# Renaming of the helper `alone`'s parameter and of its semaphores across the project, attend and ffn phases

A Trainium2 kernel in raw Bass, reviewed for correctness before it was run.

## The reference

~~~python
import numpy as np
import jax
import jax.numpy as jnp
def _softmax(x, axis=-1):
    return jax.nn.softmax(x, axis=axis)
def _gelu(x):
    return jax.nn.gelu(x, approximate=True)
def _silu(x):
    return jax.nn.silu(x)
def _sigmoid(x):
    return jax.nn.sigmoid(x)
def _layernorm(x, axis=-1, eps=1e-05):
    m = jnp.mean(x, axis=axis, keepdims=True)
    v = jnp.var(x, axis=axis, keepdims=True)
    return (x - m) / jnp.sqrt(v + eps)
def _scatter_add(tgt, idx, src, axis=0):
    return tgt.at[idx].add(src)
def _segment_sum(src, seg, n):
    return jax.ops.segment_sum(src, seg, n)
kernel_name = 'mk_adaln_d1_jaxref_r4_270ce2'
def setup_inputs(seed: int=0):
    np.random.seed(seed)
    _w = jnp.asarray
    def _L0_attn_setup():
        import jax, jax.numpy as jnp
        import numpy as np
        DIM_MODEL = 256
        NUM_HEADS = 16
        B, T = (4, 256)
        def rel_sinusoidal_enc(seq_len, dim_model):
            pos = jnp.concatenate([jnp.arange(seq_len - 1, 0, -1, dtype=jnp.float32), jnp.arange(0, -seq_len, -1, dtype=jnp.float32)])
            inv_freq = 1.0 / 10000.0 ** (2.0 * jnp.arange(dim_model // 2, dtype=jnp.float32) / dim_model)
            angles = pos[:, None] * inv_freq[None, :]
            enc = jnp.stack([jnp.sin(angles), jnp.cos(angles)], axis=-1)
            return enc.reshape(2 * seq_len - 1, dim_model)
        def rel_to_abs(s):
            b, h, l1, l2 = s.shape
            s = jnp.pad(s, ((0, 0), (0, 0), (0, 0), (0, 1)))
            s = s.reshape(b, h, l1 * (l2 + 1))
            s = jnp.pad(s, ((0, 0), (0, 0), (0, l2 - l1)))
            s = s.reshape(b, h, 1 + l1, l2)
            return s[:, :, :l1, l1 - 1:]
        key = jax.random.key(seed)
        ks = jax.random.split(key, 6)
        D = DIM_MODEL
        scale = 1.0 / np.sqrt(D)
        return {'x': jax.random.normal(ks[0], (B, T, D), dtype=jnp.float32), 'Wq': jax.random.normal(ks[1], (D, D), dtype=jnp.float32) * scale, 'bq': jnp.zeros((D,), dtype=jnp.float32), 'Wk': jax.random.normal(ks[2], (D, D), dtype=jnp.float32) * scale, 'bk': jnp.zeros((D,), dtype=jnp.float32), 'Wv': jax.random.normal(ks[3], (D, D), dtype=jnp.float32) * scale, 'bv': jnp.zeros((D,), dtype=jnp.float32), 'Wpos': jax.random.normal(ks[4], (D, D), dtype=jnp.float32) * scale, 'bpos': jnp.zeros((D,), dtype=jnp.float32), 'Wo': jax.random.normal(ks[5], (D, D), dtype=jnp.float32) * scale, 'bo': jnp.zeros((D,), dtype=jnp.float32)}
    _L0_attn_in = _L0_attn_setup()
    def _L0_ffn_setup():
        import jax, jax.numpy as jnp
        import numpy as np
        IN_F, OUT_F, BLOCK, NBLK = (256, 1024, 64, 16)
        TOPK = NBLK // 4
        key = jax.random.key(seed)
        ks = jax.random.split(key, 7)
        s = 1.0 / np.sqrt(IN_F)
        s2 = 1.0 / np.sqrt(OUT_F)
        return {'x': jax.random.normal(ks[0], (4, 1024, IN_F), jnp.float32), 'router_w': jax.random.uniform(ks[1], (NBLK, IN_F), jnp.float32, -s, s), 'router_b': jax.random.uniform(ks[2], (NBLK,), jnp.float32, -s, s), 'w1': jax.random.uniform(ks[3], (OUT_F, IN_F), jnp.float32, -s, s), 'b1': jax.random.uniform(ks[4], (OUT_F,), jnp.float32, -s, s), 'w2': jax.random.uniform(ks[5], (IN_F, OUT_F), jnp.float32, -s2, s2), 'b2': jax.random.uniform(ks[6], (IN_F,), jnp.float32, -s2, s2)}
    _L0_ffn_in = _L0_ffn_setup()
    _L0_c = _w((lambda *s: np.random.randn(*s).astype(np.float32) * 0.05)(16, 256))
    _L0_wmod = _w((lambda *s: np.random.randn(*s).astype(np.float32) * 0.05)(256, 6 * 256) * 256 ** (-0.5))
    _d = {'L0_attn_x': _L0_attn_in['x'], 'L0_attn_Wq': _L0_attn_in['Wq'], 'L0_attn_bq': _L0_attn_in['bq'], 'L0_attn_Wk': _L0_attn_in['Wk'], 'L0_attn_bk': _L0_attn_in['bk'], 'L0_attn_Wv': _L0_attn_in['Wv'], 'L0_attn_bv': _L0_attn_in['bv'], 'L0_attn_Wpos': _L0_attn_in['Wpos'], 'L0_attn_bpos': _L0_attn_in['bpos'], 'L0_attn_Wo': _L0_attn_in['Wo'], 'L0_attn_bo': _L0_attn_in['bo'], 'L0_ffn_router_w': _L0_ffn_in['router_w'], 'L0_ffn_router_b': _L0_ffn_in['router_b'], 'L0_ffn_w1': _L0_ffn_in['w1'], 'L0_ffn_b1': _L0_ffn_in['b1'], 'L0_ffn_w2': _L0_ffn_in['w2'], 'L0_ffn_b2': _L0_ffn_in['b2'], 'L0_c': _L0_c, 'L0_wmod': _L0_wmod}
    _x0 = _d['L0_attn_x']
    _d['L0_attn_x'] = jax.random.normal(jax.random.fold_in(jax.random.key(seed), 1), (16, 512, 256), dtype=_x0.dtype)
    del _x0
    return _d
def reference(L0_attn_x, L0_attn_Wq, L0_attn_bq, L0_attn_Wk, L0_attn_bk, L0_attn_Wv, L0_attn_bv, L0_attn_Wpos, L0_attn_bpos, L0_attn_Wo, L0_attn_bo, L0_ffn_router_w, L0_ffn_router_b, L0_ffn_w1, L0_ffn_b1, L0_ffn_w2, L0_ffn_b2, L0_c, L0_wmod):
    def _L0_attn_ref(x, Wq, bq, Wk, bk, Wv, bv, Wpos, bpos, Wo, bo):
        import jax, jax.numpy as jnp
        import numpy as np
        DIM_MODEL = 256
        NUM_HEADS = 16
        B, T = (4, 256)
        def rel_sinusoidal_enc(seq_len, dim_model):
            pos = jnp.concatenate([jnp.arange(seq_len - 1, 0, -1, dtype=jnp.float32), jnp.arange(0, -seq_len, -1, dtype=jnp.float32)])
            inv_freq = 1.0 / 10000.0 ** (2.0 * jnp.arange(dim_model // 2, dtype=jnp.float32) / dim_model)
            angles = pos[:, None] * inv_freq[None, :]
            enc = jnp.stack([jnp.sin(angles), jnp.cos(angles)], axis=-1)
            return enc.reshape(2 * seq_len - 1, dim_model)
        def rel_to_abs(s):
            b, h, l1, l2 = s.shape
            s = jnp.pad(s, ((0, 0), (0, 0), (0, 0), (0, 1)))
            s = s.reshape(b, h, l1 * (l2 + 1))
            s = jnp.pad(s, ((0, 0), (0, 0), (0, l2 - l1)))
            s = s.reshape(b, h, 1 + l1, l2)
            return s[:, :, :l1, l1 - 1:]
        Bsz, Tlen, D = x.shape
        H = NUM_HEADS
        dh = D // H
        Q = (x @ Wq + bq).reshape(Bsz, Tlen, H, dh).transpose(0, 2, 1, 3)
        K = (x @ Wk + bk).reshape(Bsz, Tlen, H, dh).transpose(0, 2, 1, 3)
        V = (x @ Wv + bv).reshape(Bsz, Tlen, H, dh).transpose(0, 2, 1, 3)
        Epos = rel_sinusoidal_enc(Tlen, D) @ Wpos + bpos
        E = Epos.reshape(2 * Tlen - 1, H, dh)
        scores_K = jnp.einsum('bhqd,bhkd->bhqk', Q, K)
        scores_E = rel_to_abs(jnp.einsum('bhqd,rhd->bhqr', Q, E))
        att = jax.nn.softmax((scores_K + scores_E) / np.sqrt(dh), axis=-1)
        O = jnp.einsum('bhqk,bhkd->bhqd', att, V)
        O = O.transpose(0, 2, 1, 3).reshape(Bsz, Tlen, D)
        return O @ Wo + bo
    def _L0_ffn_ref(x, router_w, router_b, w1, b1, w2, b2):
        import jax, jax.numpy as jnp
        import numpy as np
        IN_F, OUT_F, BLOCK, NBLK = (256, 1024, 64, 16)
        TOPK = NBLK // 4
        x_shape = x.shape
        xf = x.reshape(-1, IN_F)
        n = xf.shape[0]
        prob = jax.nn.softmax(xf @ router_w.T + router_b, axis=-1)
        _, idx = jax.lax.top_k(prob, TOPK)
        mask = jnp.zeros((n, NBLK), bool).at[jnp.arange(n)[:, None], idx].set(True)
        w1b = w1.reshape(NBLK, BLOCK, IN_F)
        b1b = b1.reshape(NBLK, BLOCK)
        h = jnp.einsum('nd,ibd->nib', xf, w1b) + b1b
        h = jnp.where(mask[:, :, None], h, jnp.zeros((), h.dtype))
        h = jax.nn.relu(h)
        w2b = w2.reshape(IN_F, NBLK, BLOCK)
        y = jnp.einsum('nib,dib->nd', jnp.where(mask[:, :, None], h, 0.0), w2b) + b2
        return y.reshape(x_shape)
    x = L0_attn_x
    mod = (_silu(L0_c) @ L0_wmod).reshape(L0_c.shape[0], 6, 1, -1)
    sa, ca, ga, sb, cb, gb = (mod[:, 0], mod[:, 1], mod[:, 2], mod[:, 3], mod[:, 4], mod[:, 5])
    ga = (2 * (ga >= 0) - 1) * jnp.maximum(jnp.abs(ga), 0.25)
    gb = (2 * (gb >= 0) - 1) * jnp.maximum(jnp.abs(gb), 0.25)
    h = _layernorm(x, axis=-1) * (1 + ca) + sa
    x = x + ga * _L0_attn_ref(h, L0_attn_Wq, L0_attn_bq, L0_attn_Wk, L0_attn_bk, L0_attn_Wv, L0_attn_bv, L0_attn_Wpos, L0_attn_bpos, L0_attn_Wo, L0_attn_bo)
    h = _layernorm(x, axis=-1) * (1 + cb) + sb
    x = x + gb * _L0_ffn_ref(h, L0_ffn_router_w, L0_ffn_router_b, L0_ffn_w1, L0_ffn_b1, L0_ffn_w2, L0_ffn_b2)
    return x
_drawn_inputs = setup_inputs
def setup_inputs(seed=0):
    import zlib
    import numpy as np
    out = dict(_drawn_inputs(seed))
    spreads = {'L0_attn_bq': (0.0, 0.8),
     'L0_attn_bk': (0.0, 2.0),
     'L0_attn_bv': (0.0, 0.311),
     'L0_attn_bpos': (0.0, 2.0),
     'L0_attn_bo': (0.0, 0.324)}
    factors = {'L0_attn_Wpos': 4.97, 'L0_ffn_router_b': 23.069, 'L0_ffn_b1': 33.615, 'L0_ffn_b2': 8.0}
    for name, (base, spread) in spreads.items():
        noise = np.random.default_rng([zlib.crc32(name.encode()), seed]).standard_normal(out[name].shape)
        drawn = base * np.exp(spread * noise) if base else spread * noise
        out[name] = jnp.asarray(drawn.astype(out[name].dtype))
    for name, factor in factors.items():
        out[name] = (out[name] * factor).astype(out[name].dtype)
    return out
~~~

## The kernel before

This version passed the check below.

Parts that the change does not touch are left out, as marked.

~~~python
import numpy as np
import concourse.bass as bass
from concourse import mybir
f32 = mybir.dt.float32
f16 = mybir.dt.float16
bf16 = mybir.dt.bfloat16
ALU = mybir.AluOpType
ACT = mybir.ActivationFunctionType
AX = mybir.AxisListType
P = 128
B, T, D, H = 16, 512, 256, 16
DH = D // H
F = 1024
NBLK, TOPK = 16, 4
KD = D // P
NT = T // P
FT = F // P
R, S = 8, 64
G, BG = 4, 4
EW = T + S - 1
RW = 2 * T
WS = 16.0
W2S = 64.0
SOFT = 1.0 / (WS * WS * DH ** 0.5)
EPS = 1e-5
OFF = float(2 ** 60)
SA, CA, GA, SB, CB, GB = range(6)
def split_weight(dve, chain, hi, lo, full, scale):
    chain(dve.tensor_scalar(full, full, scale, None, ALU.mult))
    chain(dve.tensor_copy(hi, full))
    return chain(dve.tensor_tensor(lo, full, hi, ALU.subtract))
def alone(eng, turnstile):
    eng.sem_inc(turnstile, 1)
class Chain:
    def __init__(self, eng, sem, base=0):
        self.eng, self.sem, self.base, self.n = eng, sem, base, 0
    def __call__(self, ins):
        self.n += 1
        ins.then_inc(self.sem, 1)
        self.eng.wait_ge(self.sem, self.base + self.n)
        return ins
def project(nc, io, scr, keep, sb, pb, sem):
    v_all, mods, ident = keep["v_all"], keep["mods"], keep["ident"]
    x_in = sb("x_in", [P, 2, NT, D], f32)
    stats = sb("stats", [P, 2, NT, 6], f32)
    mv = sb("mv", [P, 2, NT, 2], f32)
    vare = sb("vare", [P, 2, NT], f32)
    rstd = sb("rstd", [P, 2, NT], f32)
    xn = sb("xn", [P, 2, NT, D], f32)
    h_full = sb("h_full", [P, 2, KD, T], f32)
    h_hi = sb("h_hi", [P, 2, KD, T], f16)
    h_lo = sb("h_lo", [P, 2, KD, T], f16)
    w_full = sb("w_full", [P, KD, 3 * D], f32)
    w_hi = sb("w_hi", [P, KD, 3 * D], f16)
    w_lo = sb("w_lo", [P, KD, 3 * D], f16)
    wpos = sb("wpos", [P, KD, D], f32)
    enc = sb("enc", [P, KD, RW], f32)
    bias = sb("bias", [P, 3, KD], f32)
# ... lines 59 to 78 left out
    half_set = sem("half_set")
    e_neg = sem("e_neg")
    silu_ready = sem("silu_ready")
    mods_ps = sem("mods_ps")
    rows_ready = sem("rows_ready")
    w_ready = sem("w_ready")
    stats_ready = sem("stats_ready")
    aggr_ready = sem("aggr_ready")
    vare_ready = sem("vare_ready")
    rstd_ready = sem("rstd_ready")
    xn_ready = sem("xn_ready")
    t_ready = sem("t_ready")
    h_ready = sem("h_ready")
    hi_ready = sem("hi_ready")
    lo_ready = sem("lo_ready")
    qk_ready = sem("qk_ready")
    qkhi_ready = sem("qkhi_ready")
    qklo_ready = sem("qklo_ready")
    v_ready = sem("v_ready")
    v_stored = sem("v_stored")
    e_ready = sem("e_ready")
    ehi_ready = sem("ehi_ready")
    elo_ready = sem("elo_ready")
    out_done = [sem("out_done0"), sem("out_done1")]
    misc_done = sem("misc_done")
    turnstile = sem("turnstile")
    NCONST = 14
    OUTS = 12
    last = B - 1
    with nc.Block() as block:
        @block.sync
        def _(sp):
            x4 = io["x"].rearrange("b (t p) d -> b p t d", p=P)
            def load_x(b, par):
                sp.dma_start(x_in[:, par], x4[b]).then_inc(x_loaded[par], 16)
            def store_qk(b, par):
                sp.wait_ge(qklo_ready, 2 * KD * (b + 1))
                for hl, src in enumerate((qk_hi, qk_lo)):
                    for k in range(KD):
                        rng = slice(k * P, (k + 1) * P)
                        q, kk = src[:, par, k], src[:, par, KD + k]
                        sp.dma_start(scr["q_split"][hl, :, rng, b, :].rearrange("r p s -> p r s"),
                                     q.rearrange("p (r s) -> p r s", r=R)).then_inc(out_done[par], 16)
                        sp.dma_start(scr["q"][hl, rng, b, :], q).then_inc(out_done[par], 16)
                        sp.dma_start(scr["k"][hl, rng, b, :], kk).then_inc(out_done[par], 16)
            load_x(0, 0)
            load_x(1, 1)
            with sp.Fori(0, B // 2 - 1) as bb:
                for par in (0, 1):
                    b = bb * 2 + par
                    sp.wait_ge(xn_ready, b + 1)
# ... lines 130 to 142 left out
        def _(act):
# ... lines 144 to 178 left out
            for par in (0, 1):
                act.sem_inc(out_done[par], 16 * OUTS)
            for n in range(2 * KD):
                act.wait_ge(e_ready, n + 1)
# ... lines 183 to 192 left out
        @block.gpsimd
        def _(pool):
            nc.gpsimd.memset(half[:, :], -0.5).then_inc(half_set, 1)
            pool.wait_ge(half_set, 1)
            def rsqrt(b, par):
                pool.wait_ge(vare_ready, b + 1)
                nc.gpsimd.tensor_tensor(rstd[:, par], vare[:, par], half[:, :], ALU.pow).then_inc(rstd_ready, 1)
            def low(b, par):
                pool.wait_ge(hi_ready, b + 1)
                nc.gpsimd.tensor_tensor(h_lo[:, par], h_full[:, par], h_hi[:, par], ALU.subtract)\
                    .then_inc(lo_ready, 1)
            rsqrt(0, 0)
            low(0, 0)
            with pool.Fori(0, B // 2 - 1) as bb:
                for par in (0, 1):
                    rsqrt(bb * 2 + par + 1, 1 - par)
# ... lines 209 to 212 left out
        def _(dve):
# ... lines 214 to 225 left out
            for m in (CA, CB):
                own(nc.vector.tensor_scalar(mods[:, KD * m:KD * m + KD, :], mods[:, KD * m:KD * m + KD, :],
                                            1.0, None, ALU.add))
            own(nc.vector.tensor_copy(g_row[:, :, :], v_ps[0:B, 0]))
            own(nc.vector.tensor_scalar(g_sign[:, :, :], g_row[:, :, :], 0.0, 2.0, ALU.is_ge, ALU.mult))
            own(nc.vector.tensor_scalar(g_sign[:, :, :], g_sign[:, :, :], -1.0, None, ALU.add))
            own(nc.vector.tensor_tensor(g_row[:, :, :], g_row[:, :, :], g_sign[:, :, :], ALU.mult))
            own(nc.vector.tensor_scalar(g_row[:, :, :], g_row[:, :, :], 0.25, None, ALU.max))
            own(nc.vector.tensor_tensor(g_row[:, :, :], g_row[:, :, :], g_sign[:, :, :], ALU.mult))
            own(nc.vector.tensor_scalar(rows[:, 0], g_row[:, 0], 1.0 / WS, None, ALU.mult))
            own(nc.vector.tensor_tensor(rows[:, 1], g_row[:, 0], bob2[:, 0], ALU.mult))
            own(nc.vector.tensor_scalar(rows[:, 2], g_row[:, 1], 1.0 / W2S, None, ALU.mult))
            nc.vector.tensor_tensor(rows[:, 3], g_row[:, 1], bob2[:, 1], ALU.mult).then_inc(rows_ready, 1)
            for n in range(2 * KD):
                dve.wait_ge(ehi_ready, n + 1)
                nc.vector.scalar_tensor_tensor(out=e_lo[:, n // 2, (n % 2) * T:(n % 2) * T + T], in0=qk_ps[:, n],
                                               scalar=bias[:, 2, n // 2:n // 2 + 1],
                                               in1=e_hi[:, n // 2, (n % 2) * T:(n % 2) * T + T],
                                               op0=ALU.add, op1=ALU.subtract).then_inc(elo_ready, 1)
            def norm(i, par):
                b = 2 * i + par
                dve.wait_ge(x_loaded[par], 16 * i + 16)
                for t in range(NT):
                    nc.vector.bn_stats(stats[:, par, t], x_in[:, par, t]).then_inc(stats_ready, 1)
                dve.wait_ge(stats_ready, NT * (b + 1))
                alone(dve, turnstile)
                for t in range(NT):
                    nc.vector.bn_aggr(mv[:, par, t], stats[:, par, t]).then_inc(aggr_ready, 1)
                dve.wait_ge(aggr_ready, NT * (b + 1))
                nc.vector.tensor_scalar(vare[:, par], mv[:, par, :, 1], EPS, None, ALU.add).then_inc(vare_ready, 1)
                dve.wait_ge(rstd_ready, b + 1)
                for t in range(NT):
                    last_ = nc.vector.tensor_scalar(xn[:, par, t], x_in[:, par, t], mv[:, par, t, 0:1],
                                                    rstd[:, par, t:t + 1], ALU.subtract, ALU.mult)
                last_.then_inc(xn_ready, 1)
            def high(b, par):
                dve.wait_ge(h_ready, b + 1)
                nc.vector.tensor_copy(h_hi[:, par], h_full[:, par]).then_inc(hi_ready, 1)
            def qk_low(b, par):
                for m in range(2 * KD):
                    dve.wait_ge(qkhi_ready, 2 * KD * b + m + 1)
                    nc.vector.scalar_tensor_tensor(out=qk_lo[:, par, m], in0=qk_ps[:, m],
                                                   scalar=bias[:, m // KD, m % KD:m % KD + 1],
                                                   in1=qk_hi[:, par, m], op0=ALU.add, op1=ALU.subtract)\
                        .then_inc(qklo_ready, 1)
            norm(0, 0)
            high(0, 0)
            norm(0, 1)
            with dve.Fori(0, B // 2 - 1) as bb:
                for par in (0, 1):
                    b = bb * 2 + par
# ... lines 277 to 351 left out
def attend(nc, io, scr, keep, sb, pb, sem):
    v_all, ident = keep["v_all"], keep["ident"]
    NS = 4
    CH = 16
    NCH = S // CH
# ... lines 357 to 362 left out
    stat_k = sb("stat_k", [P, NS, G, BG, R], f16)
    stat_e = sb("stat_e", [P, NS, 2, B, R], f16)
    neg_max = sb("neg_max", [P, NS], f32)
    shift = sb("shift", [P, NS], f32)
    probs = sb("probs", [P, NS, T], f32)
    probs_t = [sb(f"probs_t{i}", [P, NT, B * R, CH], f32) for i in (0, 1)]
    v_head = sb("v_head", [P, B * NT, 2 * DH], f32)
    o_acc = sb("o_acc", [P, G, R, S], f32)
    s_ps = pb("s_ps", [P, NS, T], f32)
    t_ps = pb("t_ps2", [P, 2, T], f32)
    o_ps = pb("o_ps", [P, G, P], f32)
    masks_in = sem("masks_in")
    head_in = [sem("head_in0"), sem("head_in1")]
    zeroed = sem("zeroed")
    stat_ready = sem("stat_ready")
    s_ready = sem("s_ready")
    neg_ready = sem("neg_ready")
    shift_ready = sem("shift_ready")
    exp_done = sem("exp_done")
    t_ready = [sem("t_ready0"), sem("t_ready1")]
    t_out = [sem("t_out0"), sem("t_out1")]
    v_ready = sem("v_ready2")
    pv_done = sem("pv_done")
    o_ready = sem("o_ready")
    o_stored = sem("o_stored")
    turnstile_pe, turnstile_pool = sem("turnstile_pe"), sem("turnstile_pool")
    LOADS = 2 * G + 4 * G + 2 + R
    HC = CH // 2
    LAST = H * NCH
    with nc.Block() as block:
        @block.sync
        def _(sp):
            sp.dma_start(mask_b[:, :, :], io["mask_b"]).then_inc(masks_in, 16)
            sp.dma_start(mask_r[:, :], io["mask_r"]).then_inc(masks_in, 16)
            def load_head(h, hp):
                rows = bass.ds(h * DH, DH)
                def inc(dst, src):
                    sp.dma_start(dst, src).then_inc(head_in[hp], 16)
                for hl in (0, 1):
                    inc(q_shift[hp][:, hl],
                        scr["q_split"][hl, :, rows, :, :].rearrange("r d b s -> r d (b s)"))
                    for g in range(G):
                        src = scr["q"][hl, rows, g * BG:(g + 1) * BG, :].rearrange("d b i -> b d i")
                        inc(q_rep[hp][64 * hl:64 * hl + 64, g], src)
                        src = scr["k"][hl, rows, g * BG:(g + 1) * BG, :].rearrange("d b i -> b d i")
                        for twice in (0, 1):
                            inc(k_rep[hp][64 * twice:64 * twice + 64, g, hl], src)
                for r in range(R):
                    at = T - S - S * r
                    inc(e_shift[hp][DH * r:DH * r + DH, :, 0:EW],
                        scr["e"][:, rows, at:at + EW].rearrange("l d y -> d l y"))
# ... lines 414 to 424 left out
                    sp.wait_ge(s_ready, S * (h + 1) + NS)
                    load_head(h + 2, hp)
            for h in (H - 2, H - 1, H):
                sp.wait_ge(o_ready, NCH * h + 2)
                store_out(h)
            sp.wait_ge(o_stored, 16 * G * (H + 1))
        @block.gpsimd
        def _(pool):
            nc.gpsimd.memset(probs_t[1][:, :, :, :], 0.0).then_inc(zeroed, 1)
            nc.gpsimd.memset(o_acc[:, :, :, :], 0.0).then_inc(zeroed, 1)
            pool.sem_inc(s_ready, NS)
            pool.wait_ge(masks_in, 32)
            def stage(hh, hp, step, n, u):
                pool.wait_ge(s_ready, n + 1)
                q = q_rep[hp].rearrange("p g (r s) -> p g r s", r=R)[:, :, :, bass.ds(step, 1)]
                q = q.rearrange("p g r s -> p g (r s)").unsqueeze(2).to_broadcast([P, G, BG, R])
                m = mask_b[:, :, :].unsqueeze(1).to_broadcast([P, G, BG, R])
                nc.gpsimd.tensor_tensor(stat_k[:, u], q, m, ALU.mult).then_inc(stat_ready, 1)
                q = q_shift[hp][:, :, :, bass.ds(step, 1)].rearrange("p l b s -> p (l b) s")
                m = mask_r[:, :].unsqueeze(1).to_broadcast([P, 2 * B, R])
                nc.gpsimd.tensor_tensor(stat_e[:, u].rearrange("p l b r -> p (l b) r"),
                                        q.to_broadcast([P, 2 * B, R]), m, ALU.mult).then_inc(stat_ready, 1)
            with pool.Fori(0, H // 2) as hh:
                for hp in (0, 1):
                    pool.wait_ge(head_in[hp], 16 * LOADS * (hh + 1))
                    alone(pool, turnstile_pool)
                    with pool.Fori(0, S // NS) as k:
                        for u in range(NS):
                            stage(hh, hp, NS * k + u, hh * (2 * S) + (S * hp + u) + k * NS, u)
        @block.scalar
        def _(act):
            act.sem_inc(exp_done, NS)
            act.sem_inc(t_out[0], HC)
            act.sem_inc(o_ready, 1)
            act.wait_ge(zeroed, 2)
            def exp(n, u):
                act.wait_ge(shift_ready, n + 1)
                nc.scalar.activation(probs[:, u], s_ps[:, u], ACT.Exp, bias=shift[:, u:u + 1], scale=SOFT)\
                    .then_inc(exp_done, 1)
            def out_even(m, cp, q):
                act.wait_ge(t_ready[0], m + 1)
                nc.scalar.copy(probs_t[cp][:, :, :, bass.ds(q, 1)].rearrange("p j c q -> p j (c q)"),
                               t_ps[:, 0].rearrange("p (j c) -> p j c", j=NT)).then_inc(t_out[0], 1)
            def out_pv(step, at):
                act.wait_ge(pv_done, step + 1)
                nc.scalar.copy(o_acc[:, :, :, bass.ds(at, CH)],
                               o_ps[:, :, :].rearrange("p g (r s) -> p g r s", r=R)).then_inc(o_ready, 1)
            with act.Fori(0, H // 2) as hh:
                for hp in (0, 1):
                    with act.Fori(0, NCH // 2) as cc:
                        for cp in (0, 1):
# ... lines 476 to 493 left out
        def _(dve):
            dve.sem_inc(t_out[1], HC)
            nc.vector.memset(v_head[:, :, :], WS).then_inc(v_ready, 1)
            def row_max(n, u):
# ... lines 498 to 530 left out
        def _(pe):
# ... lines 532 to 541 left out
                last_.then_inc(s_ready, 1)
            def turn(n, m, u):
                par = u % 2
                pe.wait_ge(exp_done, n + (NS + 1))
                pe.wait_ge(t_out[par], m + HC)
                for j in range(NT):
                    last_ = nc.tensor.transpose(t_ps[:, par, j * P:(j + 1) * P], probs[:, u, j * P:(j + 1) * P],
                                                ident[:, :])
                last_.then_inc(t_ready[par], 1)
            def values(step, buf, copies):
                for par in (0, 1):
                    pe.wait_ge(t_out[par], step * HC + HC)
                pe.wait_ge(v_ready, copies)
                pe.wait_ge(o_ready, step + 1)
                for g in range(G):
                    for j in range(NT):
                        for b in range(BG):
                            bb = g * BG + b
                            last_ = nc.tensor.matmul(o_ps[32 * b:32 * b + 32, g], v_head[:, bb * NT + j],
                                                     probs_t[buf][:, j, bb * R:(bb + 1) * R, :],
                                                     start=(j == 0), stop=(j == NT - 1), skip_group_check=True)
                last_.then_inc(pv_done, 1)
            with pe.Fori(0, H // 2) as hh:
                for hp in (0, 1):
                    pe.wait_ge(head_in[hp], 16 * LOADS * (hh + 1))
                    alone(pe, turnstile_pe)
                    with pe.Fori(0, NCH // 2) as cc:
                        for cp in (0, 1):
                            chunk = hh * (2 * NCH) + (NCH * hp + cp) + cc * 2
                            at = cc * (-2 * CH) + (S - 1 - CH * cp)
                            def steps(k, first):
                                n, m = chunk * CH + k * NS, chunk * HC + k * 2
                                scores(hp, n, at + k * -NS, 0)
                                if not first:
                                    turn(n - 1, m - 1, 3)
                                scores(hp, n + 1, at + k * -NS - 1, 1)
                                scores(hp, n + 2, at + k * -NS - 2, 2)
                                turn(n, m, 0)
                                scores(hp, n + 3, at + k * -NS - 3, 3)
                                turn(n + 1, m, 1)
                                turn(n + 2, m + 1, 2)
                            steps(0, True)
                            with pe.Fori(1, CH // NS) as k:
                                steps(k, False)
                            values(chunk, 1 - cp, hh * NCH + (hp * (NCH // 2) + 1 + cp) + cc)
                            turn(chunk * CH + (CH - 1), chunk * HC + (HC - 1), 3)
            values(LAST, 1, LAST // 2 + 1)
def ffn(nc, io, scr, keep, sb, pb, sem, out):
    mods, ident, bv = keep["mods"], keep["ident"], keep["bv"]
    NR = 4
    w_full = sb("w_full3", [P, 2 * F], f32)
# ... lines 593 to 615 left out
    rstd = sb("rstd3", [P, NT], f32)
    h_full = sb("h_full3", [P, KD, T], f32)
    h_hi, h_lo = sb("h_hi3", [P, KD, T], f16), sb("h_lo3", [P, KD, T], f16)
    lg = sb("lg", [P, 3, NT, NBLK], f32)
    red = sb("red", [P, 4, NT], f32)
    top8 = sb("top8", [P, NT, 8], f32)
    above = sb("above", [P, NT, NBLK], f32)
    run_a = sb("run_a", [P, NT, 2 * NBLK], f32)
    run_b = sb("run_b", [P, NT, 2 * NBLK], f32)
    tie = sb("tie", [P, NT, NBLK], f32)
    keep_m = sb("keep_m", [P, NT, NBLK], f32)
    off = sb("off", [P, NT, NBLK], bf16)
    off_t = sb("off_t", [NBLK, T], bf16)
    r_full = sb("r_full", [P, NR, T], f32)
    r_hi, r_lo = sb("r_hi", [P, FT, T], f16), sb("r_lo", [P, FT, T], f16)
    y = sb("y", [P, 2, NT, D], f32)
    a_ps = pb("a_ps", [P, 2 * T], f32)
    l_ps = pb("l_ps", [P, NT, NBLK], f32)
    m_ps = pb("m_ps", [NBLK, T], bf16)
    r_ps = pb("r_ps", [P, 2, T], f32)
    f_ps = pb("f_ps", [P, NT, D], f32)
    names = ("sums_in", "sums_out", "inv_ready", "w_in0", "w_in1", "w_in2", "w_in3", "small_in", "w_split", "own",
             "half_set", "pv_scaled", "ohi_ready", "olo_ready", "xbo_ready", "wo_ready", "x2_ready", "stats_ready",
             "vare_ready", "rstd_ready", "xb2_ready", "xn_ready", "t_ready", "h_ready", "hi_ready", "lo_ready",
             "lg_ready", "le_in", "le_out", "off_ready", "offt_ps", "offt_ready", "r_ready", "relu_ready",
             "rhi_ready", "rlo_ready", "f_ready", "y_ready", "setup_own", "turnstile")
    s = {n: sem("f_" + n) for n in names}
    b_in = [sem("f_b_in0"), sem("f_b_in1")]
    y_out = [sem("f_y_out0"), sem("f_y_out1")]
    NB_IN = 6
    NOWN = 30
    last = B - 1
    with nc.Block() as block:
        @block.sync
        def _(sp):
            x4 = io["x"].rearrange("b (t p) d -> b p t d", p=P)
            out4 = out.rearrange("b (t p) d -> b p t d", p=P)
            def load(b, par):
                def inc(dst, src):
                    sp.dma_start(dst, src).then_inc(b_in[par], 16)
                one = bass.ds(b, 1)
                inc(x_in[:, par], x4[one].rearrange("o p t d -> p (o t) d"))
                inc(gates[:, par], scr["rows"][one].to_broadcast([P, 4, D]))
                for k in range(KD):
                    hs = slice(1 + k * H // KD, 1 + (k + 1) * H // KD)
                    inc(pv[:, par, k], scr["o"][hs, 0:DH, one, :].rearrange("h d o i -> h d (o i)"))
                    hs = slice(k * H // KD, (k + 1) * H // KD)
                    inc(inv[:, par, k], scr["inv"][hs, one, :].to_broadcast([H // KD, DH, T]))
            def store(b, par):
                sp.wait_ge(s["y_ready"], b + 1)
                sp.dma_start(out4[bass.ds(b, 1)].rearrange("o p t d -> p (o t) d"), y[:, par])\
                    .then_inc(y_out[par], 16)
# ... lines 668 to 685 left out
        def _(act):
# ... lines 687 to 697 left out
            act.dma_start(w3(FT, D), kp(io["w2T"])).then_inc(s["w_in2"], 16)
            act.sem_inc(y_out[0], 16)
            act.sem_inc(y_out[1], 16)
            act.wait_ge(s["small_in"], 64)
            def o_high(b, par):
# ... lines 703 to 718 left out
            def relus(b, ms):
                for m in ms:
                    act.wait_ge(s["r_ready"], b * FT + m + 1)
                    act.wait_ge(s["rlo_ready"], b * FT + m + 1)
                    nc.scalar.activation(r_full[:, m % NR], r_ps[:, m % 2], ACT.Relu, bias=b1[:, m:m + 1],
                                         scale=1.0 / WS).then_inc(s["relu_ready"], 1)
# ... lines 725 to 739 left out
        @block.gpsimd
        def _(pool):
            nc.gpsimd.memset(half[:, :], -0.5).then_inc(s["half_set"], 1)
            pool.sem_inc(s["rlo_ready"], NR)
            pool.wait_ge(s["half_set"], 1)
            def add_bo(b, par, i):
                pool.wait_ge(b_in[par], 16 * NB_IN * (i + 1))
                nc.gpsimd.tensor_tensor(x_bo[:, :, :], x_in[:, par],
                                        gates[:, par, 1].unsqueeze(1).to_broadcast([P, NT, D]), ALU.add)\
                    .then_inc(s["xbo_ready"], 1)
            def rsqrt(b):
                pool.wait_ge(s["vare_ready"], b + 1)
                nc.gpsimd.tensor_tensor(rstd[:, :], vare[:, :], half[:, :], ALU.pow).then_inc(s["rstd_ready"], 1)
            def add_b2(b, par):
# ... lines 754 to 756 left out
            def low(b):
                pool.wait_ge(s["hi_ready"], b + 1)
                nc.gpsimd.tensor_tensor(h_lo[:, :, :], h_full[:, :, :], h_hi[:, :, :], ALU.subtract)\
                    .then_inc(s["lo_ready"], 1)
            def relu_low(b, ms):
                for m in ms:
                    pool.wait_ge(s["rhi_ready"], b * FT + m + 1)
                    nc.gpsimd.tensor_tensor(r_lo[:, m], r_full[:, m % NR], r_hi[:, m], ALU.subtract)\
                        .then_inc(s["rlo_ready"], 1)
            def body(b, par, i, ahead=True):
                relu_low(b, range(0, FT // 2))
# ... lines 768 to 777 left out
            add_bo(1, 1, 0)
            with pool.Fori(0, B // 2 - 1) as bb:
                for par in (0, 1):
                    body(bb * 2 + par, par, bb)
# ... lines 782 to 784 left out
        def _(dve):
            setup = Chain(dve, s["setup_own"])
            dve.wait_ge(s["sums_in"], 16)
            nc.vector.reciprocal(sums[:, :], sums[:, :]).then_inc(s["inv_ready"], 1)
# ... lines 789 to 795 left out
                w = w3(n, width)
                setup(nc.vector.tensor_scalar(w, w, scale, None, ALU.mult))
                setup(nc.vector.tensor_copy(hi[:, :, :], w))
                nc.vector.tensor_tensor(lo[:, :, :], w, hi[:, :, :], ALU.subtract).then_inc(s["w_split"], 1)
            setup(nc.vector.memset(run_a[:, :, :], 0.0))
            setup(nc.vector.memset(run_b[:, :, :], 0.0))
            dve.wait_ge(s["small_in"], 64)
            def scale_pv(b, par, i):
                dve.wait_ge(b_in[par], 16 * NB_IN * (i + 1))
                nc.vector.tensor_tensor(pv[:, par], pv[:, par], inv[:, par], ALU.mult).then_inc(s["pv_scaled"], 1)
                dve.wait_ge(s["ohi_ready"], b + 1)
                for k in range(KD):
                    last_ = nc.vector.scalar_tensor_tensor(out=o_lo[:, k], in0=pv[:, par, k], scalar=bv[:, k:k + 1],
                                                           in1=o_hi[:, k], op0=ALU.add, op1=ALU.subtract)
                last_.then_inc(s["olo_ready"], 1)
            def residual_norm(b, par):
                own = Chain(dve, s["own"], base=b * NOWN)
                dve.wait_ge(s["wo_ready"], b + 1)
                own(nc.vector.tensor_tensor(x2[:, :, :], a_ps[:, :].rearrange("p (t d) -> p t d", t=NT),
                                            gates[:, par, 0].unsqueeze(1).to_broadcast([P, NT, D]), ALU.mult))
                dve.wait_ge(s["xbo_ready"], b + 1)
                own(nc.vector.tensor_tensor(x2[:, :, :], x2[:, :, :], x_bo[:, :, :], ALU.add))
                for t in range(NT):
                    own(nc.vector.bn_stats(stats[:, t], x2[:, t]))
                for t in range(NT):
                    alone(dve, s["turnstile"])
                    own(nc.vector.bn_aggr(mv[:, t], stats[:, t]))
                nc.vector.tensor_scalar(vare[:, :], mv[:, :, 1], EPS, None, ALU.add).then_inc(s["vare_ready"], 1)
                dve.wait_ge(s["rstd_ready"], b + 1)
                for t in range(NT):
                    last_ = nc.vector.tensor_scalar(xn[:, t], x2[:, t], mv[:, t, 0:1], rstd[:, t:t + 1],
                                                    ALU.subtract, ALU.mult)
                last_.then_inc(s["xn_ready"], 1)
                return own
            def high(b):
                dve.wait_ge(s["h_ready"], b + 1)
                nc.vector.tensor_copy(h_hi[:, :, :], h_full[:, :, :]).then_inc(s["hi_ready"], 1)
            def choose(b, own):
                wide = lambda ap: ap.unsqueeze(2).to_broadcast([P, NT, NBLK])
                z, e, p = lg[:, 0], lg[:, 1], lg[:, 2]
                dve.wait_ge(s["lg_ready"], b + 1)
                own(nc.vector.scalar_tensor_tensor(out=p, in0=l_ps[:, :, :], scalar=1.0 / WS,
                                                   in1=rb[:, :].unsqueeze(1).to_broadcast([P, NT, NBLK]),
                                                   op0=ALU.mult, op1=ALU.add))
                own(nc.vector.tensor_reduce(red[:, 0], p, AX.X, ALU.max))
                nc.vector.tensor_tensor(z, p, wide(red[:, 0]), ALU.subtract).then_inc(s["le_in"], 1)
                dve.wait_ge(s["le_out"], b + 1)
                own(nc.vector.tensor_reduce(red[:, 1], e, AX.X, ALU.add))
                own(nc.vector.reciprocal(red[:, 2], red[:, 1]))
                own(nc.vector.tensor_tensor(p, e, wide(red[:, 2]), ALU.mult))
                for t in range(NT):
                    alone(dve, s["turnstile"])
                    own(nc.vector.max(top8[:, t], p[:, t]))
                least = top8[:, :, TOPK - 1:TOPK].to_broadcast([P, NT, NBLK])
                own(nc.vector.tensor_tensor(above[:, :, :], p, least, ALU.is_gt))
                own(nc.vector.tensor_tensor(run_a[:, :, NBLK:], p, least, ALU.is_equal))
                own(nc.vector.tensor_copy(tie[:, :, :], run_a[:, :, NBLK:]))
                own(nc.vector.tensor_reduce(red[:, 3], above[:, :, :], AX.X, ALU.add))
                src, dst = run_a, run_b
                for d in (1, 2, 4, 8):
                    own(nc.vector.tensor_tensor(dst[:, :, NBLK:], src[:, :, NBLK:], src[:, :, NBLK - d:2 * NBLK - d],
                                                ALU.add))
                    src, dst = dst, src
                own(nc.vector.tensor_tensor(keep_m[:, :, :], src[:, :, NBLK:], wide(red[:, 3]), ALU.add))
                own(nc.vector.scalar_tensor_tensor(out=keep_m[:, :, :], in0=keep_m[:, :, :], scalar=TOPK + 0.5,
                                                   in1=tie[:, :, :], op0=ALU.is_le, op1=ALU.mult))
                own(nc.vector.tensor_tensor(keep_m[:, :, :], keep_m[:, :, :], above[:, :, :], ALU.add))
                assert own.n == NOWN, own.n
                nc.vector.tensor_scalar(off[:, :, :], keep_m[:, :, :], -1.0, OFF, ALU.add, ALU.mult)\
                    .then_inc(s["off_ready"], 1)
            def relu_high(b, ms):
                for m in ms:
                    dve.wait_ge(s["relu_ready"], b * FT + m + 1)
                    nc.vector.tensor_copy(r_hi[:, m], r_full[:, m % NR]).then_inc(s["rhi_ready"], 1)
            def finish(b, par, i):
                dve.wait_ge(y_out[par], 16 * (i + 1))
                dve.wait_ge(s["f_ready"], b + 1)
                nc.vector.tensor_tensor(y[:, par], f_ps[:, :, :],
                                        gates[:, par, 2].unsqueeze(1).to_broadcast([P, NT, D]), ALU.mult)\
                    .then_inc(s["setup_own"], 1)
                dve.wait_ge(s["setup_own"], setup.n + b + 1)
                dve.wait_ge(s["xb2_ready"], b + 1)
                nc.vector.tensor_tensor(y[:, par], y[:, par], x2_b2[:, par], ALU.add).then_inc(s["y_ready"], 1)
            def body(b, par, i, ahead=True):
                relu_high(b, range(0, FT // 2))
# ... lines 881 to 900 left out
        def _(pe):
# ... lines 902 to 947 left out
            def down(b, ts):
                for t in ts:
                    n = 0
                    for k in range(FT):
                        if t == 0:
                            pe.wait_ge(s["rlo_ready"], b * FT + k + 1 + NR)
                        for r, w in parts(r_hi, r_lo, w2_hi, w2_lo):
                            last_ = nc.tensor.matmul(f_ps[:, t], r[:, k, t * P:(t + 1) * P], w[:, k],
                                                     start=(n == 0), stop=(n == 3 * FT - 1))
                            n += 1
                if NT - 1 in ts:
                    last_.then_inc(s["f_ready"], 1)
            def body(b, first=False):
                pe.wait_ge(s["offt_ready"], b + 1)
# ... lines 962 to 965 left out
                if not first:
                    pe.wait_ge(s["y_ready"], b)
                down(b, (0, 1))
                logits(b + 1)
# ... lines 970 to 984 left out
            hidden(last, range(0, FT))
            pe.wait_ge(s["y_ready"], last)
            down(last, range(0, NT))
def program(nc, io, out):
    scr = {
        "q": nc.dram_tensor("q_scratch", [2, D, B, T], f16, kind="Internal").ap(),
        "k": nc.dram_tensor("k_scratch", [2, D, B, T], f16, kind="Internal").ap(),
        "q_split": nc.dram_tensor("qs_scratch", [2, R, D, B, S], f16, kind="Internal").ap(),
        "e": nc.dram_tensor("e_scratch", [2, D, RW], f16, kind="Internal").ap(),
        "o": nc.dram_tensor("o_scratch", [H + 1, 2 * DH, B, T], f32, kind="Internal").ap(),
        "inv": nc.dram_tensor("inv_scratch", [H, B, T], f32, kind="Internal").ap(),
        "rows": nc.dram_tensor("rows_scratch", [B, 4, D], f32, kind="Internal").ap(),
    }
    from contextlib import ExitStack
    def tools(ctx):
        return (lambda n, sh, dt: ctx.enter_context(nc.sbuf_tensor(n, sh, dt)),
                lambda n, sh, dt: ctx.enter_context(nc.psum_tensor(n, sh, dt)),
                lambda n: ctx.enter_context(nc.semaphore(n)))
# ... lines 1003 to 1016 left out
def kernel(**inputs):
# ... lines 1018 to 1048 left out
    io = {k: nc.dram_tensor("in_" + k, v.shape, mybir.dt.from_np(v.dtype), kind="ExternalInput").ap()
          for k, v in arrays.items()}
    out = nc.dram_tensor("out_x", (B, T, D), f32, kind="ExternalOutput").ap()
# ... lines 1052 to 1055 left out
~~~

## The change

The change gives the semaphores handed to the helper `alone` a new name, `passage` in place of `turnstile`, in all three phases of the kernel. The helper still emits one `sem_inc` of 1 on the calling engine at the same places. No instruction, count, buffer or order is meant to change. The aim is a clearer vocabulary only.

~~~diff
--- before.py
+++ after.py
@@ -28,10 +28,10 @@
 def split_weight(dve, chain, hi, lo, full, scale):
     chain(dve.tensor_scalar(full, full, scale, None, ALU.mult))
     chain(dve.tensor_copy(hi, full))
     return chain(dve.tensor_tensor(lo, full, hi, ALU.subtract))
-def alone(eng, turnstile):
-    eng.sem_inc(turnstile, 1)
+def alone(eng, passage):
+    eng.sem_inc(passage, 1)
 class Chain:
     def __init__(self, eng, sem, base=0):
         self.eng, self.sem, self.base, self.n = eng, sem, base, 0
     def __call__(self, ins):
@@ -100,9 +100,9 @@
     ehi_ready = sem("ehi_ready")
     elo_ready = sem("elo_ready")
     out_done = [sem("out_done0"), sem("out_done1")]
     misc_done = sem("misc_done")
-    turnstile = sem("turnstile")
+    passage = sem("passage")
     NCONST = 14
     OUTS = 12
     last = B - 1
     with nc.Block() as block:
@@ -247,9 +247,9 @@
                 dve.wait_ge(x_loaded[par], 16 * i + 16)
                 for t in range(NT):
                     nc.vector.bn_stats(stats[:, par, t], x_in[:, par, t]).then_inc(stats_ready, 1)
                 dve.wait_ge(stats_ready, NT * (b + 1))
-                alone(dve, turnstile)
+                alone(dve, passage)
                 for t in range(NT):
                     nc.vector.bn_aggr(mv[:, par, t], stats[:, par, t]).then_inc(aggr_ready, 1)
                 dve.wait_ge(aggr_ready, NT * (b + 1))
                 nc.vector.tensor_scalar(vare[:, par], mv[:, par, :, 1], EPS, None, ALU.add).then_inc(vare_ready, 1)
@@ -384,9 +384,9 @@
     v_ready = sem("v_ready2")
     pv_done = sem("pv_done")
     o_ready = sem("o_ready")
     o_stored = sem("o_stored")
-    turnstile_pe, turnstile_pool = sem("turnstile_pe"), sem("turnstile_pool")
+    passage_pe, passage_pool = sem("passage_pe"), sem("passage_pool")
     LOADS = 2 * G + 4 * G + 2 + R
     HC = CH // 2
     LAST = H * NCH
     with nc.Block() as block:
@@ -446,9 +446,9 @@
                                         q.to_broadcast([P, 2 * B, R]), m, ALU.mult).then_inc(stat_ready, 1)
             with pool.Fori(0, H // 2) as hh:
                 for hp in (0, 1):
                     pool.wait_ge(head_in[hp], 16 * LOADS * (hh + 1))
-                    alone(pool, turnstile_pool)
+                    alone(pool, passage_pool)
                     with pool.Fori(0, S // NS) as k:
                         for u in range(NS):
                             stage(hh, hp, NS * k + u, hh * (2 * S) + (S * hp + u) + k * NS, u)
         @block.scalar
@@ -563,9 +563,9 @@
                 last_.then_inc(pv_done, 1)
             with pe.Fori(0, H // 2) as hh:
                 for hp in (0, 1):
                     pe.wait_ge(head_in[hp], 16 * LOADS * (hh + 1))
-                    alone(pe, turnstile_pe)
+                    alone(pe, passage_pe)
                     with pe.Fori(0, NCH // 2) as cc:
                         for cp in (0, 1):
                             chunk = hh * (2 * NCH) + (NCH * hp + cp) + cc * 2
                             at = cc * (-2 * CH) + (S - 1 - CH * cp)
@@ -637,9 +637,9 @@
     names = ("sums_in", "sums_out", "inv_ready", "w_in0", "w_in1", "w_in2", "w_in3", "small_in", "w_split", "own",
              "half_set", "pv_scaled", "ohi_ready", "olo_ready", "xbo_ready", "wo_ready", "x2_ready", "stats_ready",
              "vare_ready", "rstd_ready", "xb2_ready", "xn_ready", "t_ready", "h_ready", "hi_ready", "lo_ready",
              "lg_ready", "le_in", "le_out", "off_ready", "offt_ps", "offt_ready", "r_ready", "relu_ready",
-             "rhi_ready", "rlo_ready", "f_ready", "y_ready", "setup_own", "turnstile")
+             "rhi_ready", "rlo_ready", "f_ready", "y_ready", "setup_own", "passage")
     s = {n: sem("f_" + n) for n in names}
     b_in = [sem("f_b_in0"), sem("f_b_in1")]
     y_out = [sem("f_y_out0"), sem("f_y_out1")]
     NB_IN = 6
@@ -817,9 +817,9 @@
                 own(nc.vector.tensor_tensor(x2[:, :, :], x2[:, :, :], x_bo[:, :, :], ALU.add))
                 for t in range(NT):
                     own(nc.vector.bn_stats(stats[:, t], x2[:, t]))
                 for t in range(NT):
-                    alone(dve, s["turnstile"])
+                    alone(dve, s["passage"])
                     own(nc.vector.bn_aggr(mv[:, t], stats[:, t]))
                 nc.vector.tensor_scalar(vare[:, :], mv[:, :, 1], EPS, None, ALU.add).then_inc(s["vare_ready"], 1)
                 dve.wait_ge(s["rstd_ready"], b + 1)
                 for t in range(NT):
@@ -843,9 +843,9 @@
                 own(nc.vector.tensor_reduce(red[:, 1], e, AX.X, ALU.add))
                 own(nc.vector.reciprocal(red[:, 2], red[:, 1]))
                 own(nc.vector.tensor_tensor(p, e, wide(red[:, 2]), ALU.mult))
                 for t in range(NT):
-                    alone(dve, s["turnstile"])
+                    alone(dve, s["passage"])
                     own(nc.vector.max(top8[:, t], p[:, t]))
                 least = top8[:, :, TOPK - 1:TOPK].to_broadcast([P, NT, NBLK])
                 own(nc.vector.tensor_tensor(above[:, :, :], p, least, ALU.is_gt))
                 own(nc.vector.tensor_tensor(run_a[:, :, NBLK:], p, least, ALU.is_equal))
~~~

## The check

The check is the build for the chip, then a run in the instruction-level simulator with its race detector on. The run must end, and the outputs must be finite and agree with the reference within bounds. The ways it can end:

A. it passes
B. a data race: two accesses to the same memory (SBUF, PSUM or DRAM) that nothing orders, a PSUM bank conflict among them
C. a semaphore race: a wait that different increments can meet, or an increment or clear that is not ordered with a wait and can change what the wait sees
D. deadlock or hang: instructions wait on each other for ever, whether the build finds the cycle, the simulator stops, or the run times out
E. NaN or inf turns up in an output or on the way
F. wrong values: finite, but they differ from the reference by more than the check allows
G. a read of memory that was never written or still holds another tile's data, or an access out of bounds
H. the build refuses the kernel: no space, an operand or instruction that the hardware rules do not allow, or a check of the builder such as low-precision accumulation
I. the chip stops the program with an error

## The review, before the run

The diff replaces an identifier and touches no operand, shape, wait value or loop bound. The risks are therefore an incomplete rename, a name collision, and an effect of the semaphore's name on the build.

**Completeness of the rename.** The old name is visible in these places:
- the parameter and body of `alone`
- `turnstile = sem("turnstile")` in `project`, used in `norm`
- the pair `turnstile_pe, turnstile_pool` in `attend`, used once by the tensor engine and once by the pool engine
- the entry `"turnstile"` in the `names` tuple of `ffn`, used in `residual_norm` and in `choose`

The nine hunks cover every one of them. `s = {n: sem("f_" + n) for n in names}` keys the dictionary by the new string, and both readers use `s["passage"]`, so there is no KeyError. In `attend` the tuple assignment keeps its order: `passage_pe` goes to `pe` and `passage_pool` to `pool`, so no engine picks up another's semaphore.

**Left-out lines.** A use of the old name there would raise a NameError or KeyError while the kernel is built. The omitted parts are stated to be untouched, so such a use would have to have been missed. Each declared semaphore already has its visible user: the vector engine in `project` and `ffn`, and `pe` and `pool` in `attend`. This is the place that deserves the least trust, but nothing points to a leftover.

**Collisions.** The new names are `passage`, `passage_pe`, `passage_pool` and `f_passage`. No visible tensor, semaphore or local variable bears any of them. The parameter `passage` of `alone` shadows nothing, because the helper is at module level.

**Number and order of semaphores.** Each `sem(...)` call stays at its old position, and the `names` tuple keeps its length and its last slot. Allocation by order of creation therefore gives the same semaphores as before.

**Increment counts.** These semaphores have no visible wait, so no threshold depends on them.
- `project`: `norm(0, 0)`, `norm(0, 1)` and the loop's batches give one increment per batch, 16 in all.
- `attend`: `Fori(0, H // 2)` with two `hp` gives 16 on each engine.
- `ffn`: four in `residual_norm` and four in `choose` per batch, 8 × 16 = 128.

These totals equal those of the version that passed. Each semaphore has a single incrementing engine, so no wait can be met by a different increment.

**Ordering of data.** The real orders are untouched:
- In `project`, `dve.wait_ge(stats_ready, NT * (b + 1))` precedes the `bn_aggr` reads, and `aggr_ready` precedes `vare`.
- In `ffn`, every `bn_stats`, `bn_aggr` and `max` still goes through `own`, which waits on its own increment.
- The count behind `assert own.n == NOWN` holds: 2 + 4 + 4 in `residual_norm`, then 2 + 3 + 4 + 4 + 4 + 3 in `choose`, which makes 30. `alone` does not pass through the chain and does not alter that count.
- In `attend`, `head_in` still gates both inner loops before the increment, at 16 × `LOADS` per head of one parity.

**PSUM, SBUF and DRAM.** No allocation, bank, access pattern or DMA changes. The accumulation flags in `values` and `down` are the same. Buffer reuse through `t_out`, `exp_done`, `o_ready`, `rlo_ready` and `y_ready` keeps its thresholds.

**Numerics and uninitialised reads.** Scales, the float16 splits, the top-4 selection and the memsets are as before, so the outputs should be those of the earlier version.

**Place of least trust:** an unseen use of the old name in the omitted lines, which would fail while the kernel is built.

Chances: A 97%, B 0.5%, C 0.5%, D 0.4%, E 0.1%, F 0.3%, G 0.1%, H 1%, I 0.1%.

Forecast: A.

## The result

The version passed the check.

## Which parts matter

Each of these was run through the same check:

- the change without its part at lines 32 to 33 (from `def alone(eng, turnstile):`) of the kernel before: passed the check
- the change without its part at lines 104 to 251 (from `turnstile = sem("turnstile")`) of the kernel before: passed the check

## Why

The diff changes identifiers only. In the changed lines no operand, shape, wait threshold, loop bound or increment amount differs, so the version could fail only through a name that does not resolve, a swapped semaphore or an effect of the name itself.

**The helper.** `def alone(eng, passage):` with `eng.sem_inc(passage, 1)` is called by position in every printed call, as in `alone(dve, passage)`. The parameter's name is therefore private to the helper. The run with lines 32 to 33 left unchanged passed, which confirms that the helper may keep the old word while every caller uses the new one. Renaming only the parameter and not the body would have raised a NameError at the first call while the kernel was built (not run).

**`project`.** `passage = sem("passage")` is a local that `norm` reads as a closure. The run without the part at lines 104 to 251 passed: there the phase keeps both its old definition and its old use. The pair is self-contained. Renaming only one of the two would have left an undefined name at build time (not run).

**`attend`.** `passage_pe, passage_pool = sem("passage_pe"), sem("passage_pool")` keeps its order. `alone(pool, passage_pool)` and `alone(pe, passage_pe)` each keep a counter with one incrementing engine. Each sits in `Fori(0, H // 2)` with two values of `hp`, which gives 8 × 2 = 16 increments per engine. No visible line waits on either.

**`ffn`.** The semaphores come from `s = {n: sem("f_" + n) for n in names}`, so the string in `names` is the key. The last entry became `"passage"`, and both users read `s["passage"]`. Had the tuple kept `"turnstile"`, the lookup would have raised a KeyError at build time (not run). The tuple keeps its length and the entry keeps its place.

**What orders the data.** These increments order nothing through a visible wait. The orders that matter are on untouched lines.
- In `project`, `dve.wait_ge(stats_ready, NT * (b + 1))` comes before the `bn_aggr` reads, and `dve.wait_ge(aggr_ready, NT * (b + 1))` comes before `vare` is formed.
- In `ffn`, `own` waits on its own increment after each instruction.
- `alone` does not go through `own`, so the check `assert own.n == NOWN, own.n` still meets 10 calls in `residual_norm` and 20 in `choose`, which is 30.
- In `attend`, `pe.wait_ge(head_in[hp], 16 * LOADS * (hh + 1))` and its twin on the pool engine still stand before the increment and the inner loop.

**Numerics.** The weight splits, scales, memsets and accumulation flags are as in the earlier version, which passed.

**What is not settled.** The three passing runs do not say what the `sem_inc` inside `alone` is for. Every run keeps it at every place, so whether the kernel needs it was not run. A version with the two names in `attend` exchanged was not run either. The runs also cannot exclude a use in the left-out lines that never executes, though any name used while building had to resolve.

## On a chip

A simulator pass does not show how the many completion increments from several engines behave on a chip: the Trainium skill, on its page "VectorE: DVE Perf Modes", reports a known trn2 bug in which high-rate event-accel semaphore increments from one engine can deadlock another. By the code shown, the rename leaves the number and places of these increments as they were, so that question is the same as for the version before; no chip run is shown.

## The review in hindsight

The forecast was right. The deciding step was the completeness check: it paired each definition of the old name with its users, phase by phase, and noted that the `ffn` dictionary takes its keys from the `names` tuple. That reduces the change to name resolution. The observation that "These semaphores have no visible wait, so no threshold depends on them" then leaves no new race or hang to be seen in the printed lines.

There is one small flaw. The review gives "16 in all" for `project` and "8 × 16 = 128" for `ffn` as settled totals. The loop bodies that call `norm`, and the bodies that call `residual_norm` and `choose`, are partly left out, so one call per batch is an inference from the batch-indexed waits. Only the 16 increments per engine in `attend` can be counted from printed lines. The forecast does not depend on it, because the diff moves no call and the comparison with the earlier version is enough.

## What to carry to other kernels

For a rename, pair every definition with its uses scope by scope, and treat strings that become dictionary keys as names too. A positional parameter's name is independent of its callers, and a function's local definition and use can keep the old name while the rest is renamed; the two partial versions that passed show this for `alone` and for `project`. Then check that no instruction, operand, increment, wait or order of creation moved and that each semaphore keeps its engine; anything that did move needs its own argument about ordering.
